# A change to a kernel

A Trainium2 kernel in Tile for eight cores. Each change is traced through the code before it is run; then its result is given, and at the end why.

## The reference

~~~python
import numpy as np
import jax
import jax.numpy as jnp
def _softmax(x, axis=-1):
    return jax.nn.softmax(x, axis=axis)
def _gelu(x):
    return jax.nn.gelu(x, approximate=True)
def _silu(x):
    return jax.nn.silu(x)
def _sigmoid(x):
    return jax.nn.sigmoid(x)
def _layernorm(x, axis=-1, eps=1e-05):
    m = jnp.mean(x, axis=axis, keepdims=True)
    v = jnp.var(x, axis=axis, keepdims=True)
    return (x - m) / jnp.sqrt(v + eps)
def _scatter_add(tgt, idx, src, axis=0):
    return tgt.at[idx].add(src)
def _segment_sum(src, seg, n):
    return jax.ops.segment_sum(src, seg, n)
kernel_name = 'mk_seq_postln_d1_jaxref_r8_5bcde5'
def setup_float32(seed: int=0):
    np.random.seed(seed)
    _w = jnp.asarray
    def _L0_attn_setup():
        import jax, jax.numpy as jnp
        import numpy as np
        HEADS = 64
        DIM_HEAD = 64
        SCALE = DIM_HEAD ** (-0.5)
        EPS = 1e-06
        key = jax.random.key(0)
        ks = jax.random.split(key, 6)
        b, s, dim = (2, 512, 128)
        inner = HEADS * DIM_HEAD
        std = 0.02
        return {'x': jax.random.normal(ks[0], (b, s, dim), dtype=jnp.float32), 'Wq': jax.random.normal(ks[1], (dim, inner), dtype=jnp.float32) * std, 'Wk': jax.random.normal(ks[2], (dim, inner), dtype=jnp.float32) * std, 'Wv': jax.random.normal(ks[3], (dim, inner), dtype=jnp.float32) * std, 'Wo': jax.random.normal(ks[4], (inner, dim), dtype=jnp.float32) * std, 'bo': jnp.zeros((dim,), dtype=jnp.float32)}
    _L0_attn_in = _L0_attn_setup()
    def _L0_ffn_setup():
        import jax, jax.numpy as jnp
        import numpy as np
        BLOCK = 16
        _GRID = jnp.array([0.0, 0.5, 1.0, 1.5, 2.0, 3.0, 4.0, 6.0], dtype=jnp.float32)
        _MID = jnp.array([0.25, 0.75, 1.25, 1.75, 2.5, 3.5, 5.0], dtype=jnp.float32)
        def fp4_quant_dequant(x):
            shape = x.shape
            xb = x.reshape(shape[:-1] + (shape[-1] // BLOCK, BLOCK))
            scale = jnp.max(jnp.abs(xb), axis=-1, keepdims=True) / 6.0
            scale = jnp.maximum(scale, jnp.float32(1e-12))
            xn = xb / scale
            idx = jnp.searchsorted(_MID, jnp.abs(xn))
            q = _GRID[idx] * jnp.sign(xn) * scale
            return q.reshape(shape)
        def fp4_linear(x, w):
            xq = fp4_quant_dequant(x)
            wq = fp4_quant_dequant(w)
            return jnp.einsum('bsk,nk->bsn', xq, wq)
        key = jax.random.key(0)
        k1, k2, k3, k4 = jax.random.split(key, 4)
        H, I = (128, 352)
        x = jax.random.normal(k1, (4, 512, H), dtype=jnp.float32)
        w_gate = jax.random.normal(k2, (I, H), dtype=jnp.float32) * 0.02
        w_up = jax.random.normal(k3, (I, H), dtype=jnp.float32) * 0.02
        w_down = jax.random.normal(k4, (H, I), dtype=jnp.float32) * 0.02
        return {'x': x, 'w_gate': w_gate, 'w_up': w_up, 'w_down': w_down}
    _L0_ffn_in = _L0_ffn_setup()
    _d = {'L0_attn_x': _L0_attn_in['x'], 'L0_attn_Wq': _L0_attn_in['Wq'], 'L0_attn_Wk': _L0_attn_in['Wk'], 'L0_attn_Wv': _L0_attn_in['Wv'], 'L0_attn_Wo': _L0_attn_in['Wo'], 'L0_attn_bo': _L0_attn_in['bo'], 'L0_ffn_w_gate': _L0_ffn_in['w_gate'], 'L0_ffn_w_up': _L0_ffn_in['w_up'], 'L0_ffn_w_down': _L0_ffn_in['w_down']}
    _x0 = _d['L0_attn_x']
    _d['L0_attn_x'] = jax.random.normal(jax.random.fold_in(jax.random.key(0), 1), (32, 256, 128), dtype=_x0.dtype)
    del _x0
    return _d
def reference_float32(L0_attn_x, L0_attn_Wq, L0_attn_Wk, L0_attn_Wv, L0_attn_Wo, L0_attn_bo, L0_ffn_w_gate, L0_ffn_w_up, L0_ffn_w_down):
    def _L0_attn_ref(x, Wq, Wk, Wv, Wo, bo):
        import jax, jax.numpy as jnp
        import numpy as np
        HEADS = 64
        DIM_HEAD = 64
        SCALE = DIM_HEAD ** (-0.5)
        EPS = 1e-06
        b, s, dim = x.shape
        h, dh = (HEADS, DIM_HEAD)
        q = (x @ Wq).reshape(b, s, h, dh)
        k = (x @ Wk).reshape(b, s, h, dh)
        v = (x @ Wv).reshape(b, s, h, dh)
        q = jax.nn.relu(q) * SCALE
        k = jax.nn.relu(k)
        kv = jnp.einsum('bsid,bsjd->bsdj', k, v)
        out = jnp.einsum('bsid,bsdj->bsij', q, kv)
        q_norm = jnp.einsum('bsid,bsd->bsi', q, k.sum(axis=2))
        out = out / (q_norm[..., None] + EPS)
        out = out.reshape(b, s, h * h)
        return out @ Wo + bo
    def _L0_ffn_ref(x, w_gate, w_up, w_down):
        import jax, jax.numpy as jnp
        import numpy as np
        BLOCK = 16
        _GRID = jnp.array([0.0, 0.5, 1.0, 1.5, 2.0, 3.0, 4.0, 6.0], dtype=jnp.float32)
        _MID = jnp.array([0.25, 0.75, 1.25, 1.75, 2.5, 3.5, 5.0], dtype=jnp.float32)
        def fp4_quant_dequant(x):
            shape = x.shape
            xb = x.reshape(shape[:-1] + (shape[-1] // BLOCK, BLOCK))
            scale = jnp.max(jnp.abs(xb), axis=-1, keepdims=True) / 6.0
            scale = jnp.maximum(scale, jnp.float32(1e-12))
            xn = xb / scale
            idx = jnp.searchsorted(_MID, jnp.abs(xn))
            q = _GRID[idx] * jnp.sign(xn) * scale
            return q.reshape(shape)
        def fp4_linear(x, w):
            xq = fp4_quant_dequant(x)
            wq = fp4_quant_dequant(w)
            return jnp.einsum('bsk,nk->bsn', xq, wq)
        gate = fp4_linear(x, w_gate)
        y = fp4_linear(x, w_up)
        h = jax.nn.silu(gate) * y
        return fp4_linear(h, w_down)
    x = L0_attn_x
    x = _layernorm(x + _L0_attn_ref(x, L0_attn_Wq, L0_attn_Wk, L0_attn_Wv, L0_attn_Wo, L0_attn_bo), axis=-1)
    x = _layernorm(x + _L0_ffn_ref(x, L0_ffn_w_gate, L0_ffn_w_up, L0_ffn_w_down), axis=-1)
    return x
_drawn_inputs = setup_float32
def setup_float32(seed=0):
    import zlib
    import numpy as np
    out = dict(_drawn_inputs(seed))
    spreads = {'L0_attn_bo': (0.0, 0.1)}
    factors = {'L0_attn_Wk': 5.071, 'L0_ffn_w_gate': 5.777, 'L0_ffn_w_up': 5.683, 'L0_ffn_w_down': 5.703}
    for name, (base, spread) in spreads.items():
        noise = np.random.default_rng([zlib.crc32(name.encode()), seed]).standard_normal(out[name].shape)
        drawn = base * np.exp(spread * noise) if base else spread * noise
        out[name] = jnp.asarray(drawn.astype(out[name].dtype))
    for name, factor in factors.items():
        out[name] = (out[name] * factor).astype(out[name].dtype)
    return out
def setup_inputs():
    return {k: jnp.asarray(v).astype(jnp.bfloat16) for k, v in setup_float32(0).items()}
def reference(**inputs):
    out = reference_float32(**{k: v.astype(jnp.float32) for k, v in inputs.items()})
    return jax.tree.map(lambda v: v.astype(jnp.bfloat16), out)
~~~

## The kernel

This version passes the check below. Parts that the changes do not touch are left out, as marked.

~~~python
# ... lines 1 to 3 stand in the diff
dt = mybir.dt
ACT = mybir.ActivationFunctionType
ALU = mybir.AluOpType
AX = mybir.AxisListType
F32, BF, FH, I32 = dt.float32, dt.bfloat16, dt.float16, dt.int32
NCH = 4
H = 64
GROUPS = [7, 7, 7, 7, 6, 6, 6, 6, 6, 6]
KSLOT = 10
QB = 1
# ... lines 14 to 30 stand in the diff
        self.skip_if = self.allow = self.on_commit = self.on_assign = None
        self.done, self.end, self.eng = False, 0.0, None
# ... lines 33 to 41 stand in the diff
    def lat(a, b):
        if a == b:
            return {"PE": 0.0, "ACT": 0.05, "DVE": 0.13, "POOL": 0.1}[a]
        return 0.2 if a == "PE" else 0.07 if b == "PE" else 0.12
    def schedule(self, res):
        free = {"PE": 0.0, "ACT": 0.0, "DVE": 0.0, "POOL": 0.0}
        tok = {k: [0.0] * n for k, n in res.items()}
        mode = None
# ... lines 50 to 56 left out
        out = []
        work = {"PE": 0.0, "ACT": 0.0, "DVE": 0.0, "POOL": 0.0}
        def assign(o):
            ready.append(o)
# ... lines 61 to 67 stand in the diff
        def finish(o):
            o.done = True
            for u in users.get(id(o), ()):
                u.nd -= 1
# ... lines 72 to 77 left out
        while left:
# ... lines 79 to 84 left out
            for o in ready:
# ... lines 86 to 90 left out
                tr = max([sorted(tok[r])[n - 1] for r, n in need.items()], default=0.0)
                for eng, dur, fn in o.options:
                    est = max([free[eng], o.t0, tr] + [d.end + self.lat(d.eng, eng) for d in o.deps])
                    sw = 0.0
# ... lines 95 to 101 stand in the diff
            _, est, o, dur, fn = best[eng]
            ready.remove(o)
            for r in o.acq:
                tok[r].remove(min(tok[r]))
            o.eng, o.start, o.end = eng, est, est + dur
            work[eng] -= dur
            if eng == "PE":
                mode = o.mode
# ... lines 110 to 125 left out
            for r in o.rel:
                tok[r].append(o.end + 0.07)
            if o.on_commit:
                o.on_commit(eng)
            out.append((est, len(out), fn))
            finish(o)
# ... lines 132 to 140 stand in the diff
def kernel(tc, ins, outs):
    nc = tc.nc
    ins = {k: v[tuple([slice(None)] * len(v.shape))] for k, v in ins.items()}
    x = ins["L0_attn_x"].flatten_outer_dims()
    out = outs[0][:, :, :].flatten_outer_dims()
    with ExitStack() as st:
        cst = st.enter_context(tc.tile_pool(name="cst", bufs=1))
        big = st.enter_context(tc.tile_pool(name="big", bufs=2))
# ... lines 149 to 176 stand in the diff
        nc.vector.tensor_copy(out=identh[:], in_=ident[:])
# ... lines 178 to 188 stand in the diff
        EN = {DV: nc.vector, PO: nc.gpsimd}
        ST = {}
        def pj(shape, dtype, name, key):
            ST[key] = ps.tile(shape, dtype, name=name, tag="pj", bufs=4)
            return ST[key]
        def xt_pe(c):
# ... lines 195 to 203 stand in the diff
            for k in range(4):
                w = W[wname][:, (h0 + k) * 64:(h0 + k + 1) * 64]
                for s in range(2):
                    nc.tensor.matmul(p[64 * s:64 * s + 64, k], lhsT=w, rhs=xT[:, c, :, 64 * s:64 * s + 64], start=True, stop=True)
        def relu_dve(out, in_):
            nc.vector.tensor_scalar(out=out, in0=in_, scalar1=0.0, scalar2=None, op0=ALU.max)
# ... lines 210 to 220 left out
        def k_pe(c, gi, o):
            if ("accb", c) not in ST:
                ST["acc", c] = wrk.tile([128, 4, 128], F32, name="acc", bufs=1)
                ST["accb", c] = wrk.tile([128, KSLOT, 4, 128], FH, name="accb", bufs=1)
            proj("Wk", c, gi * 4, ("K", c, gi))
        NA = {c: 0 for c in range(NCH)}
        KD = {c: [] for c in range(NCH)}
        KA = {c: [] for c in range(NCH)}
# ... lines 229 to 241 left out
        KS, VE, QE, ATP, WOL = {}, {}, {}, {}, {}
        def add_k(c):
            ev = []
            last = None
# ... lines 246 to 253 stand in the diff
                e.allow = lambda eng, c=c: eng == DV or NA[c] < KSLOT - 1
                e.on_assign = lambda eng, c=c: NA.__setitem__(c, NA[c] + (eng == AC))
                ev.append(e)
            prev = None
            for i in range(4):
                prev = g.op([(PE, 0.62, lambda c=c, i=i: ks_pe(c, i, i + 1))], ev + ([prev] if prev else []), T("KS", c, i / 4), mode="C", cols=1150, bon=BON["KS"], acq=["pj"] if i == 0 else [])
            KS[c] = g.op([(AC, 0.16, lambda c=c: ks_act(c))], [prev], T("KS", c, 1), rel=["pj"])
        def v_alloc(c):
            if ("V", c) not in ST:
                ST["V", c] = big.tile([128, 65, 128], FH, name="V")
            return ST["V", c]
        def q_alloc(c):
            if ("Q", c) not in ST:
                ST["Q", c] = big.tile([128, 128, 64], FH, name="Q")
            return ST["Q", c]
        def ksb(c):
            return ST["ks", c][:].to_broadcast([128, 4, 128])
        def add_v(c):
            free = ATP.get(c - 2, [])
# ... lines 273 to 279 stand in the diff
                    nc.scalar.copy(out=v_alloc(c)[:, gi * 4:gi * 4 + 4], in_=ST["V", c, gi][:])
# ... lines 281 to 289 stand in the diff
            free = ATP.get(c - 2, [])
# ... lines 291 to 306 stand in the diff
            for s in range(n):
                for r in range(2):
# ... lines 309 to 325 stand in the diff
                ST["tmp"] = wrk.tile([128, KSLOT, 4, 128], FH, name="accb", bufs=1)[:].rearrange("p a b c -> p (a b c)").bitcast(F32)[:, 0:1792].rearrange("p (m r n j) -> p m r n j", m=2, r=2, n=7)
            ST["at2", c, gi] = ST["tmp"][:, i, :, :n]
            nc.scalar.copy(out=ST["at2", c, gi], in_=ST["at", c, gi][:, :, :n, 0:64])
        TMPN = [0]
        def add_att(c):
            ATP[c] = []
            oe = []
# ... lines 333 to 344 stand in the diff
                    m.acq = ["tmp"]
                    oe[-1] = g.op([(PO, 0.27 * n, lambda c=c, gi=gi: at_o(c, gi, PO, ST["at2", c, gi]))], [m], pr, rel=["tmp"])
            return oe
        def wo_pe(c, b):
            if b == 0:
# ... lines 350 to 352 left out
                else:
                    ST["y", c] = [pj([128, 128], F32, "yu", ("yu", c, u))[:] for u in range(2)]
            y, O = ST["y", c], ST["O", c]
            for j in range(b * 8, b * 8 + 8):
# ... lines 357 to 369 stand in the diff
            def s3():
                return src().rearrange("p (b k) -> p b k", k=16)
            def o1():
                X["am"] = wrk.tile([128, nb], F32, name="am" + tag)
                nc.vector.tensor_reduce(out=X["am"][:], in_=s3(), axis=AX.X, op=ALU.max, apply_absolute_value=True)
            def o2():
                X["sc"] = wrk.tile([128, nb], F32, name="sc" + tag)
                nc.vector.tensor_scalar(out=X["sc"][:], in0=X["am"][:], scalar1=(1.0 + 2.0 ** -22) / 6.0, scalar2=1e-12, op0=ALU.mult, op1=ALU.max)
            def o3():
                X["rc"] = wrk.tile([128, nb], F32, name="rc" + tag)
                nc.vector.reciprocal(out=X["rc"][:], in_=X["sc"][:])
            def o4(eng):
                X["v"] = wrk.tile([128, n], F32, name="v" + tag, tag="qv", bufs=QB)
                EN[eng].tensor_tensor(out=X["v"][:].rearrange("p (b k) -> p b k", k=16), in0=s3(), in1=X["rc"][:].unsqueeze(2).to_broadcast([128, nb, 16]), op=ALU.mult)
            def o5():
                X["A"] = wrk.tile([128, n], F32, name="A" + tag, tag="qP", bufs=QB)
                nc.scalar.activation(out=X["A"][:], in_=X["v"][:], func=ACT.Abs, scale=2.0 ** 22 - 4.0)
            def o6():
                X["t"] = wrk.tile([128, n], F32, name="t" + tag, tag="qt", bufs=QB)
                nc.vector.scalar_tensor_tensor(out=X["t"][:], in0=X["A"][:], scalar=1.5 * 2.0 ** 22, in1=X["v"][:], op0=ALU.max, op1=ALU.subtract)
            def o7():
                nc.vector.scalar_tensor_tensor(out=X["v"][:], in0=X["A"][:], scalar=1.5 * 2.0 ** 22, in1=X["t"][:], op0=ALU.max, op1=ALU.subtract)
            def o8(eng):
                o = outt()
                EN[eng].tensor_tensor(out=o.rearrange("p (b k) -> p b k", k=16), in0=X["v"][:].rearrange("p (b k) -> p b k", k=16), in1=X["sc"][:].unsqueeze(2).to_broadcast([128, nb, 16]), op=ALU.mult)
# ... lines 395 to 409 stand in the diff
                for t in range(3):
                    nc.tensor.transpose(tp[:, t * 128:(t + 1) * 128], wq8[:, k * 384 + t * 128:k * 384 + (t + 1) * 128], identh[:])
            def d_t():
                tp = pj([128, 3, 128], BF, "tpw", ("tpw", 2))
# ... lines 414 to 426 left out
        def add_ln(X, key, zdep, us, pr, out, deps2=[]):
            n = len(us)
            ops = []
            for u in us:
                def st1(u=u):
                    X["bst", key, u] = wrk.tile([128, 6], F32, name="bst", bufs=4)
                    nc.vector.bn_stats(out=X["bst", key, u][:], in_=X[key][:, u - us[0]])
                def st2(u=u):
                    if ("mv", key) not in X:
                        X["mv", key] = wrk.tile([128, n, 2], F32, name="mv%d" % n, bufs=4)
                    nc.vector.bn_aggr(out=X["mv", key][:, u - us[0]], in_=X["bst", key, u][:])
                a = g.op([(DV, 0.2, st1)], zdep, pr)
                ops.append(g.op([(DV, 0.075, st2)], [a], pr))
            def r1():
                X["rs", key] = wrk.tile([128, n], F32, name="rs%d" % n, bufs=4)
                nc.gpsimd.tensor_scalar(out=X["rs", key][:], in0=X["mv", key][:, :, 1], scalar1=1e-5, scalar2=None, op0=ALU.add)
            def r2():
                nc.gpsimd.tensor_tensor(out=X["rs", key][:], in0=X["rs", key][:], in1=nhalf[:, 0:n], op=ALU.pow)
# ... lines 445 to 457 stand in the diff
            tg = "%d" % n
# ... lines 459 to 467 stand in the diff
                return X["x1"][:, u - u0]
            x1 = add_ln(X, "z", [z], us, pr(1), x1a)
            def xqa():
# ... lines 471 to 477 stand in the diff
                    nc.tensor.transpose(X["tp"][:, u], X["xq"][:, u * 128:(u + 1) * 128], identh[:])
            def t2():
                X["xqT"] = wrk.tile([128, n, 128], FH, name="xqT" + tg, bufs=3 - n)
                nc.scalar.copy(out=X["xqT"][:], in_=X["tp"][:])
            o = g.op([(PE, 0.1 * n, t1)], [xq], pr(3), mode="A", cols=128 * n, bon=BON["F"], acq=["pj"])
            o = g.op([(AC, 0.06 + 0.1 * n, t2)], [o], pr(3), rel=["pj"])
            hs = []
            for u in us:
                def gu(u=u):
                    X["ga", u] = pj([128, 352], F32, "ga", ("ga", c, u))
                    X["up", u] = pj([128, 352], F32, "up", ("up", c, u))
                    for nm, w in (("ga", "g"), ("up", "u")):
                        nc.tensor.matmul(X[nm, u][:], lhsT=X["xqT"][:, u - u0], rhs=WT[w][:, 0:352], start=True, stop=True)
                def si(u=u):
                    X["sg", u] = wrk.tile([128, 352], F32, name="sg", bufs=1)
                    nc.scalar.activation(out=X["sg", u][:], in_=X["ga", u][:], func=ACT.Silu)
                def hh(u=u):
                    if "h" not in X:
                        X["h"] = wrk.tile([128, n, 352], F32, name="h" + tg, tag="h", bufs=HB)
                    nc.vector.tensor_tensor(out=X["h"][:, u - u0], in0=X["up", u][:], in1=X["sg", u][:], op=ALU.mult)
                a = g.op([(PE, 0.36, gu)], [o] + wres, pr(4), mode="A", cols=704, bon=BON["F"], acq=["pj", "pj"])
                b = g.op([(AC, 0.35, si)], [a], pr(4), rel=["pj"], acq=["sg"])
                hs.append(g.op([(DV, 0.44, hh)], [b], pr(4), rel=["pj", "sg"]))
            def hqa():
# ... lines 502 to 508 stand in the diff
                    for t in range(3):
                        m = 128 if t < 2 else 96
                        nc.tensor.transpose(X["tph"][:m, t, u], X["hq"][:, u, t * 128:t * 128 + m], ident[:])
            def t4():
                X["hqT"] = wrk.tile([128, 3, n, 128], BF, name="hqT" + tg, tag="hqT", bufs=HB)
                nc.scalar.copy(out=X["hqT"][:, 0:2], in_=X["tph"][:, 0:2])
                nc.scalar.copy(out=X["hqT"][:96, 2], in_=X["tph"][:96, 2])
            o = g.op([(PE, 0.22 * n, t3)], [hq], pr(7), mode="A", cols=384 * n, bon=BON["F"], acq=["pj"])
            o = g.op([(AC, 0.12 + 0.31 * n, t4)], [o], pr(7), rel=["pj"])
            def dn():
                X["dn"] = pj([128, n, 128], F32, "dn", ("dn", c, k))
                for u in range(n):
                    for t in range(3):
                        m = 128 if t < 2 else 96
                        nc.tensor.matmul(X["dn"][:, u], lhsT=X["hqT"][:m, t, u], rhs=WT["d"][:m, t], start=t == 0, stop=t == 2)
            def z2():
                X["z2"] = wrk.tile([128, n, 128], F32, name="z2" + tg, bufs=3 - n)
# ... lines 526 to 532 stand in the diff
        for c in range(NCH):
# ... lines 534 to 556 stand in the diff
~~~

## The check

Each version is built for the chip and then run in the instruction-level simulator with its race detector on. The run must end, and the outputs must be finite and agree with the reference within bounds. A version can fail by a data race, a semaphore race, a deadlock, NaN or inf, wrong values, a read of memory that it has not written, or a refusal by the build. The simulator fills memory that was never written with NaN and refuses most reads of bytes that still belong to an earlier tile. Tile gives a tile its slot at its first write; tiles of one tag take their slots in the order in which the code first writes them, while other ready work may be reordered; a deadlock over slots is found when the kernel is built. The race detector takes semaphore waits and drains, with what follows from them, as order. Queue order serves between TensorE's matmuls and transposes, except in the row-tile case below; on another engine it does not order a compute instruction's write after an earlier compute instruction's read, whatever the distance. It also counts as data races, when nothing orders them, two engines on one PSUM bank and 32-partition quadrant, reads included; two matmuls from different row tiles of one tiling mode into one bank and quadrant; and two Pool instructions in which different Q7 cores both read or both write the same 16 partitions, the cores being counted from each operand's start partition. A wait on an engine's compute instruction covers its earlier compute instructions. Most reads of SBUF or PSUM bytes last written under another tensor's name are refused, padding included.

## Change 1, to the kernel above

~~~diff
--- before.py
+++ after.py
@@ -1,3 +1,4 @@
+import struct
 from contextlib import ExitStack
 import concourse.bass as bass
 from concourse import masks, mybir
@@ -14,17 +15,23 @@
 HB = 1
 UNIT = 0.265
 PERIOD = 25.0
-BIAS = 0.5
+BIAS = {"K": (0.0, 0.0, 0.5, 0.5), "V": (0.0, 0.5, 0.5, 0.3), "Q": (0.0, 0.5, 0.5, 0.3), "M": (0.0, 2.0, 2.0, 2.0), "F": (0.5, 0.5, 0.5, 0.0)}
 PRW = 0.03
+STARVE = 0.6
+LA = 0.5
 TICK = 3.4133
 SWP = 0.3
 BON = {"K": 0.0, "KS": 0.0, "V": 0.0, "Q": 0.0, "A": 0.6, "W": 0.2, "F": 0.6, "WQ": 0.0}
+BASE = {"K": -0.9, "KS": -0.6, "V": 0.0, "Q": 0.1, "A": 0.9, "W": 1.95, "F": 2.2, "WQ": -0.4}
+SPAN = {"K": 0.5, "KS": 0.1, "V": 0.8, "Q": 0.85, "A": 0.9, "W": 0.3, "F": 1.0, "WQ": 0.6}
+EPS = 8e-6 / 64
+def bf16(v):
+    b = struct.unpack("<I", struct.pack("<f", v))[0]
+    return struct.unpack("<f", struct.pack("<I", (b + 0x8000) & 0xFFFF0000))[0]
 def T(kind, c, f):
-    base = {"K": -0.9, "KS": -0.3, "V": 0.0, "Q": 0.1, "A": 1.0, "W": 1.95, "F": 2.2, "WQ": 0.9}[kind]
-    span = {"K": 0.5, "KS": 0.1, "V": 0.8, "Q": 0.85, "A": 0.9, "W": 0.3, "F": 1.0, "WQ": 0.6}[kind]
-    return (c + base + span * f) * PERIOD
+    return (c + BASE[kind] + SPAN[kind] * f) * PERIOD
 def DMA_T(nm, g):
-    return {"Wk": 12.6, "Wv": 15.8, "Wq": 19.0}[nm] + 0.8 * (g // 4)
+    return {"Wk": 12.0 if g < 4 else 13.4, "Wv": 17.2, "Wq": 20.2}[nm] + 0.8 * (g // 4)
 class Op:
     def __init__(self, options, deps, pr, mode, acq, rel, t0):
         self.options, self.deps, self.pr, self.mode, self.acq, self.rel, self.t0 = options, list(deps), pr, mode, list(acq), list(rel), t0
@@ -33,9 +40,9 @@
 class Graph:
     def __init__(self):
         self.ops = []
-    def op(self, options, deps, pr, mode=None, acq=(), rel=(), t0=0.0, cols=0, bon=0.0):
+    def op(self, options, deps, pr, mode=None, acq=(), rel=(), t0=0.0, cols=0, bon=0.0, cons=None, bias=0.0):
         o = Op(options, deps, pr, mode, acq, rel, t0)
-        o.cols, o.bon = cols, bon
+        o.cols, o.bon, o.cons, o.bias = cols, bon, cons, bias
         self.ops.append(o)
         return o
     @staticmethod
@@ -61,7 +68,8 @@
             if o.skip_if and o.skip_if():
                 return
             cand = [p for p in o.options if not o.allow or o.allow(p[0])]
-            o.options = [min(cand, key=lambda p: free[p[0]] + work[p[0]] + p[1] + (BIAS if p[0] == "DVE" and len(cand) > 1 else 0.0))]
+            now = max([d.end for d in o.deps], default=0.0)
+            o.options = [min(cand, key=lambda p: max(now, free[p[0]]) + work[p[0]] + p[1] + (o.bias if p[0] == "DVE" else 0.0))]
             work[o.options[0][0]] += o.options[0][1]
             if o.on_assign:
                 o.on_assign(o.options[0][0])
@@ -95,7 +103,7 @@
                     if eng == "PE":
                         sw = 0.17 if mode and o.mode != mode else 0.0
                         est = max(est, free[eng] + sw)
-                    key = self.key(eng, o, est, sw, free)
+                    key = self.key(eng, o, est, sw, free, work)
                     if eng not in best or key < best[eng][0]:
                         best[eng] = (key, est, o, dur, fn)
             eng = min(best, key=lambda e: best[e][1])
@@ -132,9 +140,12 @@
             left -= 1
         self.free = free
         return [fn for _, _, fn in sorted(out, key=lambda e: e[:2])]
-    def key(self, eng, o, est, sw, free):
+    def key(self, eng, o, est, sw, free, work):
         if eng == "PE":
-            return (est + (SWP if sw else 0.0) + PRW * o.pr - o.bon, o.pr)
+            starve = 0.0
+            if o.cons:
+                starve = max(0.0, min(1.0, (est + o.cons[1] - free[o.cons[0]] - work[o.cons[0]]) / 0.5)) * STARVE
+            return (est + (SWP if sw else 0.0) + PRW * o.pr - o.bon - starve, o.pr)
         return (max(est, free[eng] + 0.1), o.pr)
 def input_shard_spec():
     return {"L0_attn_x": (("core_a", "core_b", "hbm"), None, None)}
@@ -149,28 +160,41 @@
         wrk = st.enter_context(tc.tile_pool(name="wrk", bufs=2))
         ps = st.enter_context(tc.tile_pool(name="ps", bufs=1, space=bass.MemoryType.PSUM))
         xn = cst.tile([128, NCH, 2, 128], BF, name="xn")
-        nc.sync.dma_start(out=xn[:], in_=x.rearrange("(c p u) d -> p c u d", p=128, u=2))
+        xr = cst.tile([128, 2, 128], BF, name="xr")
+        xv = x[0:768, :].rearrange("(c p u) d -> p c u d", p=128, u=2)
+        wst = big.tile([128, 64, 2, 64], FH, name="O", bufs=2)
+        wsf = wst[:].rearrange("p a b c -> p (a b c)")
+        wraw, wq8, wd8 = wsf[:, 0:1120].bitcast(BF), wsf[:, 1120:1888], wsf[:, 1888:2240].bitcast(BF)
+        W = {nm: cst.tile([128, 4096], BF, name=nm) for nm in ("Wk", "Wv", "Wq")}
+        nc.sync.dma_start(out=xn[:, 0], in_=xv[:, 0])
+        def wload(nm, s):
+            nc.sync.dma_start(out=W[nm][:, s * 1024:(s + 1) * 1024], in_=ins["L0_attn_" + nm][:, s * 1024:(s + 1) * 1024])
+        wload("Wk", 0)
         bo_b = cst.tile([128, 128], BF, name="bo_b")
-        nc.scalar.dma_start(out=bo_b[:], in_=ins["L0_attn_bo"].unsqueeze(0).to_broadcast([128, 128]))
-        W = {}
-        for nm in ("Wk", "Wv", "Wq"):
-            W[nm] = cst.tile([128, 4096], BF, name=nm)
-            for s in range(4):
-                nc.sync.dma_start(out=W[nm][:, s * 1024:(s + 1) * 1024], in_=ins["L0_attn_" + nm][:, s * 1024:(s + 1) * 1024])
+        nc.scalar.dma_start(out=xn[:, 1:3], in_=xv[:, 1:3])
+        for k, nm in enumerate(("L0_ffn_w_gate", "L0_ffn_w_up")):
+            v = wraw[:, k * 384:(k + 1) * 384].rearrange("p (t d) -> p t d", d=128)
+            nc.scalar.dma_start(out=v[:, 0:2], in_=ins[nm][0:256, :].rearrange("(t p) d -> p t d", p=128))
+            nc.scalar.dma_start(out=v[0:96, 2], in_=ins[nm][256:352, :])
+        nc.scalar.dma_start(out=wraw[:, 768:1120], in_=ins["L0_ffn_w_down"][:, :])
+        for s in range(1, 4):
+            wload("Wk", s)
+        for s in range(4):
+            wload("Wv", s)
+        for s in range(4):
+            wload("Wq", s)
+        x3 = x[768:1024, :].rearrange("(h u r s) d -> r h s u d", h=2, u=2, r=2)
+        for r in range(2):
+            for h in range(2):
+                nc.sync.dma_start(out=xn[64 * r + 32 * h:64 * r + 32 * h + 32, 3], in_=x3[r, h])
+        nc.sync.dma_start(out=xr[:], in_=x[768:1024, :].rearrange("(h q) d -> q h d", q=128))
+        nc.sync.dma_start(out=bo_b[:], in_=ins["L0_attn_bo"].unsqueeze(0).to_broadcast([128, 128]))
         Wo2 = cst.tile([128, 64, 128], BF, name="Wo2")
         wo = ins["L0_attn_Wo"].rearrange("(i j) n -> i j n", i=64)
         nc.sync.dma_start(out=Wo2[0:64], in_=wo)
         nc.sync.dma_start(out=Wo2[64:128], in_=wo)
-        wst = big.tile([128, 64, 2, 64], FH, name="O", bufs=2)
-        wsf = wst[:].rearrange("p a b c -> p (a b c)")
-        wraw, wq8, wd8 = wsf[:, 0:1120].bitcast(BF), wsf[:, 1120:1888], wsf[:, 1888:2240].bitcast(BF)
         nc.gpsimd.memset(wraw[96:128, 256:384], 0.0)
         nc.gpsimd.memset(wraw[96:128, 640:768], 0.0)
-        for k, nm in enumerate(("L0_ffn_w_gate", "L0_ffn_w_up")):
-            v = wraw[:, k * 384:(k + 1) * 384].rearrange("p (t d) -> p t d", d=128)
-            nc.sync.dma_start(out=v[:, 0:2], in_=ins[nm][0:256, :].rearrange("(t p) d -> p t d", p=128))
-            nc.sync.dma_start(out=v[0:96, 2], in_=ins[nm][256:352, :])
-        nc.sync.dma_start(out=wraw[:, 768:1120], in_=ins["L0_ffn_w_down"][:, :])
         ident = cst.tile([128, 128], BF, name="ident")
         masks.make_identity(nc, ident[:])
         identh = cst.tile([128, 128], FH, name="identh")
@@ -178,11 +202,24 @@
         ident64 = cst.tile([128, 128], FH, name="ident64")
         nc.vector.tensor_scalar(out=ident64[:], in0=ident[:], scalar1=1.0 / 64, scalar2=None, op0=ALU.mult)
         xb = cst.tile([128, NCH, 2, 128], F32, name="xb")
-        nc.gpsimd.tensor_tensor(out=xb[:], in0=xn[:], in1=bo_b[:].unsqueeze(1).unsqueeze(1).to_broadcast([128, NCH, 2, 128]), op=ALU.add)
+        bob = bo_b[:].unsqueeze(1)
+        def xb_lo():
+            nc.gpsimd.tensor_tensor(out=xb[:, 0:3], in0=xn[:, 0:3], in1=bob.unsqueeze(1).to_broadcast([128, 3, 2, 128]), op=ALU.add)
+        def xb_hi():
+            nc.gpsimd.tensor_tensor(out=xb[:, 3], in0=xr[:], in1=bob.to_broadcast([128, 2, 128]), op=ALU.add)
+        e1 = cst.tile([128, 64], BF, name="e1")
+        nc.gpsimd.memset(e1[:], 1.0)
+        e2 = cst.tile([128, 8], BF, name="e2")
+        ehi = bf16(EPS / 32)
+        for p in (0, 64):
+            nc.gpsimd.memset(e2[p:p + 32], ehi)
+            nc.gpsimd.memset(e2[p + 32:p + 64], EPS / 32 - ehi)
+        zero2 = cst.tile([128, 2], F32, name="zero2")
+        nc.gpsimd.memset(zero2[:], 0.0)
         nhalf = cst.tile([128, 2], F32, name="nhalf")
         nc.gpsimd.memset(nhalf[:], -0.5)
         xT = cst.tile([128, NCH, 2, 128], BF, name="xT")
-        ores = [cst.tile([128, 2, 128], BF, name=f"ores{c}") for c in range(NCH)]
+        ores = [cst.tile([128, 2 if c < NCH - 1 else 1, 128], BF, name=f"ores{c}") for c in range(NCH + 1)]
         WT = {"g": cst.tile([128, 384], FH, name="WgT"), "u": cst.tile([128, 384], FH, name="WuT"), "d": cst.tile([128, 3, 128], BF, name="WdT")}
         g = Graph()
         PE, AC, DV, PO = "PE", "ACT", "DVE", "POOL"
@@ -195,9 +232,16 @@
             tp = pj([128, 2, 128], BF, "tp", ("tp", c))
             for u in range(2):
                 nc.tensor.transpose(tp[:, u], xn[:, c, u], ident[:])
+        wup = wsf[:, 4096:4608].bitcast(BF)
+        nc.vector.memset(wup, 0.0)
+        def warm():
+            p = pj([128, 512], F32, "pw", "pw")
+            for k in range(9):
+                nc.tensor.matmul(p[:], lhsT=wup[:, 0:128], rhs=wup, start=True, stop=True)
+        g.op([(PE, 3.9, warm)], [], -1.0, mode="A", cols=4608, t0=8.9)
         XT = []
         for c in range(NCH):
-            o = g.op([(PE, 0.22, lambda c=c: xt_pe(c))], [], c * 0.1, mode="A", cols=256, acq=["pj"], t0=11.4)
+            o = g.op([(PE, 0.22, lambda c=c: xt_pe(c))], [], c * 0.1, mode="A", cols=256, acq=["pj"], t0=11.2 + (0.9 if c in (1, 2) else 13.0 if c == 3 else 0.0))
             XT.append(g.op([(AC, 0.27, lambda c=c: nc.scalar.copy(out=xT[:, c], in_=ST["tp", c][:]))], [o], c * 0.1, rel=["pj"]))
         def proj(wname, c, h0, key):
             p = pj([128, 4, 128], F32, "pj", key)
@@ -246,8 +290,8 @@
             for gi in range(16):
                 pr = T("K", c, gi / 16)
                 deps = [XT[c]] + ([KS[c - 1]] if c else [])
-                o = g.op([(PE, UNIT, lambda c=c, gi=gi: k_pe(c, gi, None))], deps, pr, mode="B", cols=512, acq=["pj"], t0=DMA_T("Wk", gi), bon=BON["K"])
-                e = g.op([], [o], pr, rel=["pj"])
+                o = g.op([(PE, UNIT, lambda c=c, gi=gi: k_pe(c, gi, None))], deps, pr, mode="B", cols=512, acq=["pj"], t0=DMA_T("Wk", gi), bon=BON["K"], cons=("ACT", LA))
+                e = g.op([], [o], pr, rel=["pj"], bias=BIAS["K"][c])
                 e.g = gi
                 e.options = [(AC, 0.478, lambda c=c, e=e: k_act(c, e)), (DV, 0.602, lambda c=c, e=e: k_dve(c, e))]
                 e.on_commit = lambda eng, c=c, e=e: (KA if eng == AC else KD)[c].append(e)
@@ -273,7 +317,7 @@
             VE[c] = [g.op([(AC, 0.2, lambda c=c: nc.scalar.copy(out=v_alloc(c)[:, 64:65], in_=ST["ks", c][:])), (PO, 0.35, lambda c=c: nc.gpsimd.tensor_copy(out=v_alloc(c)[:, 64:65], in_=ST["ks", c][:]))], [KS[c]] + free, T("V", c, 0))]
             for gi in range(16):
                 pr = T("V", c, gi / 16)
-                o = g.op([(PE, UNIT, lambda c=c, gi=gi: proj("Wv", c, gi * 4, ("V", c, gi)))], [XT[c]] + free, pr, mode="B", cols=512, acq=["pj"], t0=DMA_T("Wv", gi), bon=BON["V"])
+                o = g.op([(PE, UNIT, lambda c=c, gi=gi: proj("Wv", c, gi * 4, ("V", c, gi)))], [XT[c]] + free, pr, mode="B", cols=512, acq=["pj"], t0=DMA_T("Wv", gi), bon=BON["V"], cons=("ACT", LA))
                 def v_dve(c=c, gi=gi):
                     nc.vector.tensor_tensor(out=v_alloc(c)[:, gi * 4:gi * 4 + 4], in0=ST["V", c, gi][:], in1=ksb(c), op=ALU.mult)
                 def v_act(c=c, gi=gi):
@@ -281,9 +325,9 @@
                 def v_mul(eng, c=c, gi=gi):
                     vs = v_alloc(c)[:, gi * 4:gi * 4 + 4]
                     EN[eng].tensor_tensor(out=vs, in0=vs, in1=ksb(c), op=ALU.mult)
-                e = g.op([(AC, 0.478, v_act), (DV, 0.602, v_dve)], [o], pr, rel=["pj"])
+                e = g.op([(AC, 0.478, v_act), (DV, 0.602, v_dve)], [o], pr, rel=["pj"], bias=BIAS["V"][c])
                 e.allow = lambda eng, c=c: eng == AC or KS[c].done
-                m = g.op([(PO, 1.107, lambda f=v_mul: f(PO)), (DV, 0.34, lambda f=v_mul: f(DV))], [e, KS[c]], pr)
+                m = g.op([(PO, 1.107, lambda f=v_mul: f(PO)), (DV, 0.34, lambda f=v_mul: f(DV))], [e, KS[c]], pr, bias=BIAS["M"][c])
                 m.skip_if = lambda e=e: e.eng == DV
                 VE[c].append(m)
         def add_q(c):
@@ -291,16 +335,17 @@
             QE[c] = []
             for gi in range(16):
                 pr = T("Q", c, gi / 16)
-                o = g.op([(PE, UNIT, lambda c=c, gi=gi: proj("Wq", c, gi * 4, ("Q", c, gi)))], [XT[c]] + free, pr, mode="B", cols=512, acq=["pj"], t0=DMA_T("Wq", gi), bon=BON["Q"])
+                o = g.op([(PE, UNIT, lambda c=c, gi=gi: proj("Wq", c, gi * 4, ("Q", c, gi)))], [XT[c]] + free, pr, mode="B", cols=512, acq=["pj"], t0=DMA_T("Wq", gi), bon=BON["Q"], cons=("ACT", LA))
                 def dst(c=c, gi=gi):
                     return q_alloc(c)[:, :, gi * 4:(gi + 1) * 4].rearrange("p t h -> p h t")
-                QE[c].append(g.op([(AC, 0.478, lambda d=dst, c=c, gi=gi: nc.scalar.activation(out=d(), in_=ST["Q", c, gi][:], func=ACT.Relu)), (DV, 0.602, lambda d=dst, c=c, gi=gi: relu_dve(d(), ST["Q", c, gi][:]))], [o], pr, rel=["pj"]))
-        ATT = [(0, 7), (7, 7), (14, 7), (21, 7), (28, 6), (34, 6), (40, 6), (46, 6), (52, 6), (58, 6)]
+                QE[c].append(g.op([(AC, 0.478, lambda d=dst, c=c, gi=gi: nc.scalar.activation(out=d(), in_=ST["Q", c, gi][:], func=ACT.Relu)), (DV, 0.602, lambda d=dst, c=c, gi=gi: relu_dve(d(), ST["Q", c, gi][:]))], [o], pr, rel=["pj"], bias=BIAS["Q"][c]))
+        ATT = [[(0, 7), (7, 7), (14, 7), (21, 7), (28, 6), (34, 6), (40, 6), (46, 6), (52, 6), (58, 6)],
+               [(0, 7), (7, 7), (14, 6), (20, 6), (26, 6), (32, 7), (39, 7), (46, 6), (52, 6), (58, 6)]]
         def at_pe(c, gi):
             if ("O", c) not in ST:
                 ST["O", c] = big.tile([128, 64, 2, 64], FH, name="O", bufs=2)
             Q, V = ST["Q", c], ST["V", c]
-            s0, n = ATT[gi]
+            s0, n = ATT[c == NCH - 1][gi]
             at = ps.tile([128, 2, 512], F32, name="at", tag="at", bufs=2)
             a4 = at[:, :, 0:455].rearrange("p r (n j) -> p r n j", j=65)
             ST["at", c, gi] = a4
@@ -309,17 +354,18 @@
                     for u in range(2):
                         tk = u * 64 + s0 + s
                         nc.tensor.matmul(a4[64 * u:64 * u + 64, r, s], lhsT=Q[64 * r:64 * r + 64, tk], rhs=V[64 * r:64 * r + 64, :, tk], start=True, stop=True)
+            for r in range(2):
+                for u in range(2):
+                    nc.tensor.matmul(a4[64 * u:64 * u + 64, r, 0:n, 64], lhsT=e1[64 * r:64 * r + 64], rhs=e2[64 * r:64 * r + 64, 0:n], start=False, stop=True, skip_group_check=True)
         def at_n1(c, gi):
-            n = ATT[gi][1]
+            n = ATT[c == NCH - 1][gi][1]
             ST["rc", c, gi] = wrk.tile([128, 2, 7], F32, name="nrm", bufs=4)[:, :, :n]
-            nc.vector.tensor_scalar(out=ST["rc", c, gi], in0=ST["at", c, gi][:, :, :n, 64], scalar1=8e-6 / 64, scalar2=None, op0=ALU.add)
-        def at_n2(c, gi):
-            nc.vector.reciprocal(out=ST["rc", c, gi], in_=ST["rc", c, gi])
+            nc.vector.reciprocal(out=ST["rc", c, gi], in_=ST["at", c, gi][:, :, :n, 64])
         def at_o(c, gi, eng, src):
-            s0, n = ATT[gi]
+            s0, n = ATT[c == NCH - 1][gi]
             EN[eng].tensor_tensor(out=ST["O", c][:].rearrange("p j r s -> p r s j")[:, :, s0:s0 + n, :], in0=src, in1=ST["rc", c, gi].unsqueeze(3).to_broadcast([128, 2, n, 64]), op=ALU.mult)
         def at_cp(c, gi):
-            n = ATT[gi][1]
+            n = ATT[c == NCH - 1][gi][1]
             i = TMPN[0] % 2
             TMPN[0] += 1
             if "tmp" not in ST:
@@ -333,12 +379,11 @@
             ofree = WOL.get(c - 2, []) + (wres if c == 1 else [])
             for gi in range(10):
                 pr = T("A", c, gi / 10)
-                n = ATT[gi][1]
-                o = g.op([(PE, 0.035 * n + 0.03, lambda c=c, gi=gi: at_pe(c, gi))], VE[c] + QE[c] + ofree, pr, mode="C", cols=65 * n, bon=BON["A"], acq=["at"])
+                n = ATT[c == NCH - 1][gi][1]
+                o = g.op([(PE, 0.035 * n + 0.06, lambda c=c, gi=gi: at_pe(c, gi))], VE[c] + QE[c] + ofree, pr, mode="C", cols=65 * n + 60, bon=BON["A"], cons=("DVE", LA), acq=["at"])
                 ATP[c].append(o)
-                a1 = g.op([(DV, 0.08, lambda c=c, gi=gi: at_n1(c, gi))], [o], pr)
-                a2 = g.op([(DV, 0.16, lambda c=c, gi=gi: at_n2(c, gi))], [a1], pr)
-                m = g.op([(DV, 0.145 * n, lambda c=c, gi=gi: at_o(c, gi, DV, ST["at", c, gi][:, :, :ATT[gi][1], 0:64]))], [a2], pr, rel=["at"])
+                a2 = g.op([(DV, 0.16, lambda c=c, gi=gi: at_n1(c, gi))], [o], pr)
+                m = g.op([(DV, 0.145 * n, lambda c=c, gi=gi: at_o(c, gi, DV, ST["at", c, gi][:, :, :ATT[c == NCH - 1][gi][1], 0:64]))], [a2], pr, rel=["at"])
                 oe.append(m)
                 if c == NCH - 1 and gi % 3 == 2:
                     m.options = [(AC, 0.12 * n, lambda c=c, gi=gi: at_cp(c, gi))]
@@ -357,13 +402,28 @@
                 for r in range(2):
                     for u in range(2):
                         nc.tensor.matmul(y[u][64 * r:64 * r + 64], lhsT=O[64 * u:64 * u + 64, j, r], rhs=Wo2[64 * u:64 * u + 64, j], start=j == 0, stop=j == 63)
+        def wo_half(h, b):
+            c = NCH - 1
+            if b == 0:
+                ST["y3", h] = [pj([128, 128], F32, "yu", ("yu", c, h, u))[:] for u in range(2)]
+            y, O = ST["y3", h], ST["O", c]
+            for j in range(b * 8, b * 8 + 8):
+                for r in range(2):
+                    for u in range(2):
+                        q = 64 * u + 32 * r
+                        nc.tensor.matmul(y[u][q:q + 32], lhsT=O[64 * u:64 * u + 64, j, r, 32 * h:32 * h + 32], rhs=Wo2[64 * u:64 * u + 64, j], start=j == 0, stop=j == 63)
+        def add_wo_half(h, oe):
+            prev = None
+            for b in range(8):
+                prev = g.op([(PE, 0.56, lambda b=b: wo_half(h, b))], (oe[5 * h:5 * h + 5] if b == 0 else [prev]), T("W", NCH - 1, (b - 4 * (1 - h)) / 8), mode="D", acq=["pj", "pj"] if b == 0 else [], t0=27.7, cols=1024, bon=BON["W"])
+            return prev
         def add_wo(c, oe):
             prev = None
             for b in range(8):
                 prev = g.op([(PE, 0.56, lambda c=c, b=b: wo_pe(c, b))], (oe if b == 0 else [prev]), T("W", c, b / 8), mode="C", acq=(["at"] if c < 2 else ["pj", "pj"]) if b == 0 else [], t0=27.7, cols=1024, bon=BON["W"])
             WOL[c] = [prev]
             return prev
-        def add_quant(tag, n, src, outt, deps, prs, t0=0.0):
+        def add_quant(tag, n, src, outt, deps, prs, t0=0.0, bias=0.0):
             nb = n // 16
             c1 = n / 960.0
             X = {}
@@ -395,15 +455,15 @@
             p1 = g.op([(DV, c1 + 0.06, o1)], deps, prs, t0=t0)
             p2 = g.op([(DV, 0.08, o2)], [p1], prs)
             p3 = g.op([(DV, 0.07 + nb * 0.0063, o3)], [p2], prs)
-            p4 = g.op([(PO, 0.1 + n * 0.00173, lambda: o4(PO)), (DV, c1 + 0.06, lambda: o4(DV))], [p3], prs, acq=["q"])
+            p4 = g.op([(PO, 0.1 + n * 0.00173, lambda: o4(PO)), (DV, c1 + 0.06, lambda: o4(DV))], [p3], prs, acq=["q"], bias=bias)
             p5 = g.op([(AC, n / 1200.0 + 0.1, o5)], [p4], prs)
             p6 = g.op([(DV, c1 + 0.06, o6)], [p5], prs)
             p7 = g.op([(DV, c1 + 0.06, o7)], [p6], prs)
-            return g.op([(PO, 0.1 + n * 0.00173, lambda: o8(PO)), (DV, c1 + 0.06, lambda: o8(DV))], [p7], prs, rel=["q"])
+            return g.op([(PO, 0.1 + n * 0.00173, lambda: o8(PO)), (DV, c1 + 0.06, lambda: o8(DV))], [p7], prs, rel=["q"], bias=bias)
         def add_weights():
             qs = []
             for k, (k0, k1, o) in enumerate(((0, 384, wq8[:, 0:384]), (384, 768, wq8[:, 384:768]), (768, 1120, wd8[:]))):
-                qs.append(add_quant("w%d" % (k // 2), k1 - k0, lambda k0=k0, k1=k1: wraw[:, k0:k1], lambda o=o: o, [], T("WQ", 0, k / 3), t0=29.0))
+                qs.append(add_quant("w%d" % (k // 2), k1 - k0, lambda k0=k0, k1=k1: wraw[:, k0:k1], lambda o=o: o, [], T("WQ", 0, k / 3), t0=14.0))
             res = []
             def gu_t(k):
                 tp = pj([128, 384], FH, "tpw", ("tpw", k))
@@ -445,13 +505,23 @@
             r = g.op([(PO, 0.18, r1)], ops, pr)
             r = g.op([(PO, 0.36 * n, r2)], [r], pr)
             res = []
+            nm = r
+            if n == 2:
+                def r3():
+                    X["nm", key] = wrk.tile([128, n], F32, name="nm%d" % n, bufs=2)
+                    nc.gpsimd.tensor_tensor(out=X["nm", key][:], in0=X["mv", key][:, :, 0], in1=X["rs", key][:], op=ALU.mult)
+                    nc.gpsimd.tensor_tensor(out=X["nm", key][:], in0=zero2[:], in1=X["nm", key][:], op=ALU.subtract)
+                nm = g.op([(PO, 0.25, r3)], [r], pr)
             for u in us:
                 def ap(u=u):
                     i = u - us[0]
                     nc.vector.tensor_scalar(out=out(u), in0=X[key][:, i], scalar1=X["mv", key][:, i, 0:1], scalar2=X["rs", key][:, i:i + 1], op0=ALU.subtract, op1=ALU.mult)
-                res.append(g.op([(DV, 0.256, ap)], [r], pr))
+                def aa(u=u):
+                    i = u - us[0]
+                    nc.scalar.activation(out=out(u), in_=X[key][:, i], func=ACT.Identity, scale=X["rs", key][:, i:i + 1], bias=X["nm", key][:, i:i + 1])
+                res.append(g.op([(DV, 0.256, ap)] if n == 1 else [(AC, 0.2, aa)], [nm], pr))
             return res
-        def add_ffn(c, wo_last, wres, us, k):
+        def add_ffn(c, wo_last, wres, us, k, half=None):
             n = len(us)
             X = {}
             u0 = us[0]
@@ -459,9 +529,14 @@
             pr = lambda i: T("F", c, (i + 0.5 * k) / 10)
             def z_dve():
                 X["z"] = wrk.tile([128, n, 128], F32, name="z" + tg, bufs=3 - n)
+                if half is not None:
+                    for u in range(2):
+                        q = slice(64 * u, 64 * u + 64)
+                        nc.vector.tensor_tensor(out=X["z"][q, 0], in0=ST["y3", half][u][q], in1=xb[q, c, half], op=ALU.add)
+                    return
                 for u in us:
                     nc.vector.tensor_tensor(out=X["z"][:, u - u0], in0=ST["y", c][u], in1=xb[:, c, u], op=ALU.add)
-            z = g.op([(DV, 0.2 * n, z_dve)], [wo_last], pr(0), rel=(["at"] if c < 2 else ["pj"] * n))
+            z = g.op([(DV, 0.4, z_dve)], [wo_last] + xbo, pr(0), rel=(["at"] if c < 2 else ["pj"] * 2))
             def x1a(u):
                 if "x1" not in X:
                     X["x1"] = wrk.tile([128, n, 128], F32, name="x1" + tg)
@@ -471,7 +546,7 @@
                 if "xq" not in X:
                     X["xq"] = wrk.tile([128, n * 128], FH, name="xq" + tg, bufs=3 - n)
                 return X["xq"][:]
-            xq = add_quant("x" + tg, n * 128, lambda: X["x1"][:].rearrange("p u d -> p (u d)"), xqa, x1, pr(2))
+            xq = add_quant("x" + tg, n * 128, lambda: X["x1"][:].rearrange("p u d -> p (u d)"), xqa, x1, pr(2), bias=BIAS["F"][c])
             def t1():
                 X["tp"] = pj([128, n, 128], FH, "tpx", ("tpx", c, k))
                 for u in range(n):
@@ -502,7 +577,7 @@
                 if "hq" not in X:
                     X["hq"] = wrk.tile([128, n, 352], BF, name="hq" + tg, tag="hq", bufs=HB)
                 return X["hq"][:].rearrange("p u d -> p (u d)")
-            hq = add_quant("h" + tg, n * 352, lambda: X["h"][:].rearrange("p u d -> p (u d)"), hqa, hs, pr(5))
+            hq = add_quant("h" + tg, n * 352, lambda: X["h"][:].rearrange("p u d -> p (u d)"), hqa, hs, pr(5), bias=BIAS["F"][c])
             def t3():
                 X["tph"] = pj([128, 3, n, 128], BF, "tph", ("tph", c, k))
                 for u in range(n):
@@ -526,7 +601,8 @@
                 nc.vector.tensor_tensor(out=X["z2"][:], in0=X["dn"][:], in1=X["x1"][:], op=ALU.add)
             o = g.op([(PE, 0.24 * n, dn)], [o], pr(8), mode="A", cols=384 * n, bon=BON["F"], acq=["pj"])
             o = g.op([(DV, 0.07 + 0.135 * n, z2)], [o], pr(8), rel=["pj"])
-            add_ln(X, "z2", [o], us, pr(9), lambda u: ores[c][:, u])
+            add_ln(X, "z2", [o], us, pr(9), (lambda u: ores[c][:, u]) if half is None else (lambda u: ores[c + half][:, 0]))
+        xbo = [g.op([(PO, 1.7, xb_lo)], [], 28.0, t0=24.0), g.op([(PO, 0.6, xb_hi)], [], 60.0, t0=24.0)]
         for c in range(NCH):
             add_k(c)
         wres = add_weights()
@@ -534,23 +610,23 @@
             add_v(c)
             add_q(c)
             oe = add_att(c)
-            wl = add_wo(c, oe)
             if c < NCH - 1:
-                add_ffn(c, wl, wres, [0, 1], 0)
+                add_ffn(c, add_wo(c, oe), wres, [0, 1], 0)
             else:
-                add_ffn(c, wl, wres, [0], 0)
-                add_ffn(c, wl, wres, [1], 1)
+                for h in range(2):
+                    add_ffn(c, add_wo_half(h, oe), wres, [0], 1.5 * h, half=h)
         order = g.schedule({"pj": 4, "at": 2, "q": QB, "sg": 1, "tmp": 2})
         E = mybir.EngineType
         with tc.manual_schedule(engines={E.PE, E.Activation, E.DVE, E.Pool}):
             for fn in order:
                 fn()
-        every = [cst.tile([128, 8, 256], BF, name=f"every{c}") for c in range(NCH)]
-        with tc.collective(replica_groups=[list(range(8))], shared_outs=[e[:] for e in every], sems=NCH) as cc:
-            for c in range(NCH):
+        every = [cst.tile([128, 8, o.shape[1] * 128], BF, name=f"every{i}") for i, o in enumerate(ores)]
+        with tc.collective(replica_groups=[list(range(8))], shared_outs=[e[:] for e in every], sems=NCH + 1) as cc:
+            for c in range(NCH + 1):
                 cc.remote_dma_broadcast_einops(every[c][:], ores[c][:].rearrange("p u d -> p (u d)"), remote_sem=cc.sems[c], repeat="R p f -> S p R f")
-            for c in range(NCH):
+            for c in range(NCH + 1):
                 cc.wait_inc(cc.sems[c], 16, acquire=[every[c][:]])
         ov = out.rearrange("(r c p u) d -> c p r (u d)", r=8, c=NCH, p=128)
-        for c in range(NCH):
-            (nc.sync if c % 2 else nc.scalar).dma_start(out=ov[c], in_=every[c][:])
+        oh = out.rearrange("(r t q) d -> t q r d", r=8, q=128)
+        for c in range(NCH + 1):
+            (nc.sync if c % 2 else nc.scalar).dma_start(out=ov[c] if c < NCH - 1 else oh[3 + c], in_=every[c][:])
~~~

### Trace

1. The diff, hunk by hunk.
 - Constants: `BIAS` becomes a table, with `BASE`, `SPAN`, `EPS` and `bf16`; `DMA_T` is retimed.
 - `Graph.op`, `assign`, `key`: `cons` and `bias` change only the Python ordering.
 - Loads: `xn` is split, chunk 3 permuted, `xr` added, `wst` allocated earlier.
 - Constants in SBUF: `e1`, `e2`, `zero2`; `xb` is built by two graph ops; `ores` has five tiles.
 - `warm`: nine matmuls on `wup` into tag `pj`.
 - Attention: `ATT` is per chunk; four new matmuls add into column 64 of `at`; the DVE add of `8e-6 / 64` is removed.
 - `wo_half` and `add_wo_half` for chunk 3, with 32-column output tiles.
 - `add_ln`: an ACT apply with `nm` for n == 2. `add_ffn`: halves.
 - Collective: five tiles, five semaphores, output views.

2. Scheduler edits. `key(..., work)` matches its call, `o.cons` and `o.bias` have defaults, and `BIAS["M"]` and the other entries have four values for `NCH = 4`. A list order that respects dependencies results. Nothing here touches memory.

3. Chunk 3 layout. Is a token lost? The view `"(h u r s) d -> r h s u d"` puts token 128h+64u+32r+s on partition 64r+32h+s, at index u. After the transpose, `xT[:, c, u, 64r+32h+s]` holds it; `proj` takes row half r and columns u*64+(32h+s). Attention writes O at partition half u, index `[j, r, 32h+s]`. `wo_half` reads `O[64 * u:64 * u + 64, j, r, 32 * h:32 * h + 32]` and writes partitions 64u+32r+s. With `xr` as `"(h q) d -> q h d"`, row q = 64u+32r+s of half h is the same token. The four DMAs cover partitions 0–31, 64–95, 32–63 and 96–127 for (r,h) = (0,0), (1,0), (0,1), (1,1) in that pairing. The mapping closes.

4. Half readiness. The last chunk's list gives 7+7+6+6+6 = 32 for the first five groups, so `oe[0:5]` covers indices 0..31, and 7+7+6+6+6 the rest. `z_dve` reads `ST["y3", half][u][q]` for q = 64u..64u+63, exactly the two quadrants that `wo_half` wrote in that tile. Row tile u always targets its own `pj` tile, so two row tiles do not share a bank. The groups of r = 0 and r = 1 in one tile lie in different quadrants, and the Trainium skill's PSUM page keeps their written bits apart. This closes.

5. `wup` and `warm`. `wup` is columns 4096..4607 of `wst`; `nc.vector.memset(wup, 0.0)` writes all of it under the same tile before the matmuls read it. wraw, wq8 and wd8 end at 2240, so nothing overlaps. `warm` writes a full 512-fp32 bank of tag `pj` and no other engine reads it. It takes no token, but Tile's own slot tracking orders the next user. The first writes of tag `O` remain wst, chunk 0, chunk 1. Closes.

6. `xb`. `xbo` is a dependency of every z, so both writes to `xb` are issued before its reads. `xr` and `bo_b` are DMA-written earlier. `zero2`, `e1` and `e2` are memset on Pool in SBUF, fully: e2 rows 0–31 and 64–95 get `ehi`, rows 32–63 and 96–127 the remainder. Closes.

7. `add_ln` for n == 2: `nm` = 0 − mean*rs, then `Identity` with scale rs and bias nm gives x*rs − mean*rs, which is right. For n == 1 the DVE path remains, and `us = [0]` indexes `mv` and `X[key]` at 0. Closes.

8. Outputs. `ores` shapes are 2,2,2,1,1; halves write `ores[3]` and `ores[4]`. `oh` has t = 0..7 and `oh[3 + c]` is 6 and 7, rows 768 and 896 of each core's 1024. Five semaphores serve five waits. Closes.

9. Attention denominators. The loop is
 `nc.tensor.matmul(a4[64 * u:64 * u + 64, r, s], ..., start=True, stop=True)`
 for s = 0..n−1, then
 `nc.tensor.matmul(a4[64 * u:64 * u + 64, r, 0:n, 64], lhsT=e1[...], rhs=e2[..., 0:n], start=False, stop=True, skip_group_check=True)`.
 Operand shapes: 64×64 by 64×n, n ≤ 7 ≤ 8. The tile is `[128, 2, 512]` F32, so each r is one 2 KiB bank, and row tile r stays in bank r. No bank conflict between row tiles.

10. Do the new matmuls add or overwrite? The PSUM page says that a start matmul clears the written bits of the whole 2 KiB bank on the quadrants it writes, then sets those of its own columns; a matmul without start adds where the bit is set and overwrites where it is clear. Follow u = 0, r = 0, n = 7, quadrants 0 and 1 of bank 0:
 - s = 0: bits cleared, columns 0..64 set.
 - s = 1: bits of all 512 columns cleared, columns 65..129 set. Column 64 is now clear; its data stays.
 - s = 3: only columns 195..259 set.
 - s = 6: only columns 390..454 set.
 The new matmul addresses columns 64, 129, 194, 259, 324, 389 and 454. Only 454 has its bit set. The other six are overwritten.

11. Could an intervening matmul restore the bits? Between the loop and the new matmuls there is no other line. For u = 1 the quadrants are 2 and 3, so u = 0 and u = 1 cannot help each other. With r = 1 the bank differs. The PE completes matmuls in issue order, so no schedule changes this. `skip_group_check=True` silences a check and does not alter the bits.

12. What is written? The sum over 64 rows is 32*ehi + 32*(EPS/32 − ehi) = EPS = 8e-6/64 = 1.25e-7. So six of seven tokens lose their query·ksum denominator and hold 1.25e-7. `at_n1` now takes `nc.vector.reciprocal` of column 64 directly, giving about 8e6.

13. Size of the result. x is of unit scale over 128 dims, so q and v are about 0.02*11.3 = 0.23 per element. With Wk scaled by 5.071, the key sum over 64 relu heads is near 29, or 0.46 if scaled by 1/64, as `EPS = 8e-6 / 64` and `ident64` suggest. The numerator over 64 dims is then of order 0.1. Times 8e6 this is near 1e6. `O` is allocated as `FH`, whose largest finite value is 65504. So `at_o` writes inf of both signs into O for most tokens. `wo_pe` then sums inf*Wo with mixed signs, which gives NaN in y, and layernorm spreads it over the token's row.

14. Weighing. The layout, halves, warm-up and collective close. The deciding fault is step 10, certain on every schedule because the order is within one engine: all but the last token of each attention group have the denominator replaced by epsilon. Were the quotient to stay in range the outcome would be wrong values, but the fp16 `O` overflows first. The forecast is therefore inf or NaN on the way. The remaining doubt is whether the simulator clears the bits over the whole bank, as the chip does.

Verdict before the run: it produces NaN or inf (chance of passing: 17 in 100).

### Result

The version produced NaN or inf.

~~~text
concourse.bass_interp.WorkerFailure: Worker process crashed during simulation: 1 (exit code 1), 2 (exit code 1), 3 (exit code 1), 4 (exit code 1), 5 (exit code 1), 6 (exit code 1), 7 (exit code 1), 8 (exit code 1)
Worker 1 raised bass_rust.NonfiniteError: the PE array's copy of I-1995's weights has 3262 nonfinite elements, 79.638671875%
(The other workers' errors are in this exception's `raised`, and on stderr.)
~~~

## Trying a fix

Step 10 already found this fault. The 3262 nonfinite elements at 79.638671875% imply 4096 weights, likely one 64-by-64 `O` slice: 54 of its 64 tokens are not last in their group, and some small quotients stay finite. Epsilon can follow each product before the next `start=True` clears its bit.

~~~diff
--- before.py
+++ after.py
@@ -355,7 +355,5 @@
                         tk = u * 64 + s0 + s
                         nc.tensor.matmul(a4[64 * u:64 * u + 64, r, s], lhsT=Q[64 * r:64 * r + 64, tk], rhs=V[64 * r:64 * r + 64, :, tk], start=True, stop=True)
-            for r in range(2):
-                for u in range(2):
-                    nc.tensor.matmul(a4[64 * u:64 * u + 64, r, 0:n, 64], lhsT=e1[64 * r:64 * r + 64], rhs=e2[64 * r:64 * r + 64, 0:n], start=False, stop=True, skip_group_check=True)
+                        nc.tensor.matmul(a4[64 * u:64 * u + 64, r, s, 64:65], lhsT=e1[64 * r:64 * r + 64], rhs=e2[64 * r:64 * r + 64, 0:1], start=False, stop=True, skip_group_check=True)
         def at_n1(c, gi):
             n = ATT[c == NCH - 1][gi][1]
~~~

Each epsilon matmul now meets a set bit in column 64, so it adds. The next token's start clears bits but keeps the data. Bank, row tile, quadrants and flags are those already used, and no further matmul gets `skip_group_check`. A group issues 4n short matmuls where it issued four, with no new memory. The remaining risk is a second fault in the half-chunk output, the normalisation or the collective, which the worker crash would have hidden. Chance of passing: 84 in 100.

The patched version passed the check.

The patch cures the fault: the run confirms finite, agreeing outputs, in simulation only, as the patched version was not run on a chip. It gives up the change's one epsilon matmul per bank and half, for one per token. Columns 1 to 7 of `e2` now go unread, and `at_pe`'s estimate was left as it was. "No further matmul gets `skip_group_check`" is false: a group now issues 4n matmuls with it, not four.

## Why change 1 failed

The deciding rule is in the Trainium skill's PSUM page: a start matmul clears the written bits, not the data, of its whole 2 KiB bank on the quadrants it writes, and a later matmul without start overwrites wherever the bit is clear.

Before the change the same start flags were harmless, because nothing accumulated and DVE added the epsilon.

On a chip the denominators would be lost too, since the page measured this clearing on trn2 silicon.

The trace in hindsight. Step 10 decided it, with steps 12 and 13 carrying it to fp16 overflow. Step 1's "change only the Python ordering" and step 2's "Nothing here touches memory" are too wide: `assign` also picks which engine's function writes, and `bias` enters that choice, and the returned order sets the order of first writes, hence of slots. Step 12's "six of seven tokens" holds for groups of seven; in groups of six it is five of six. The result, with the pass of the patched version, settles step 14's doubt about whole-bank clearing in the simulator. Step 13's NaN in `y` was not seen: the simulator stopped at the weights.

To carry over. When a matmul with `start=False` is added onto columns written by several `start=True` matmuls in one PSUM bank and quadrant, work out which columns still have their written bit after the last start.
